# A change to a kernel

A Trainium2 kernel in raw Bass. Each change is traced through the code before it is run; then its result is given, and at the end why.

## The inputs

The reference program's inputs, by name, type and shape:

~~~text
x: float32 [3125, 128]
src: int32 [50000]
dst: int32 [50000]
edge_attr_64: float32 [50000, 64]
edge_type_6: int32 [50000]
L0_gnn_W1l: float32 [128, 128]
L0_gnn_b1: float32 [128]
L0_gnn_W1r: float32 [128, 128]
L0_gnn_W2l: float32 [128, 128]
L0_gnn_b2: float32 [128]
L0_gnn_W2r: float32 [128, 128]
L1_gnn_nw1: float32 [128, 128]
L1_gnn_nb1: float32 [128]
L1_gnn_nw2: float32 [128, 128]
L1_gnn_nb2: float32 [128]
L1_gnn_ew1: float32 [64, 128]
L1_gnn_eb1: float32 [128]
L1_gnn_ew2: float32 [128, 128]
L1_gnn_eb2: float32 [128]
L1_gnn_m0w1: float32 [384, 128]
L1_gnn_m0b1: float32 [128]
L1_gnn_m0w2: float32 [128, 128]
L1_gnn_m0b2: float32 [128]
L1_gnn_m1w1: float32 [384, 128]
L1_gnn_m1b1: float32 [128]
L1_gnn_m1w2: float32 [128, 128]
L1_gnn_m1b2: float32 [128]
L1_gnn_aw1: float32 [128, 128]
L1_gnn_ab1: float32 [128]
L1_gnn_aw2: float32 [128, 128]
L1_gnn_ab2: float32 [128]
L2_gnn_W_l: float32 [6, 128, 128]
L2_gnn_W_r: float32 [6, 128, 128]
L2_gnn_b: float32 [6, 128]
L2_gnn_emb: float32 [6, 128]
L2_gnn_gamma: float32 [128]
L2_gnn_beta: float32 [128]
L3_gnn_W: float32 [128, 128]
L3_gnn_b: float32 [128]
~~~

## The kernel

This version passes the check below. Parts that the changes do not touch are left out, as marked.

~~~python
from contextlib import ExitStack
import concourse.bass as bass
from concourse import mybir
from concourse.alu_op_type import AluOpType as ALU
F32 = mybir.dt.float32
I32 = mybir.dt.int32
ACT = mybir.ActivationFunctionType
AX_X = mybir.AxisListType.X
DVE_ENGINE = (mybir.EngineType.DVE,)
PE_ENGINE = (mybir.EngineType.PE,)
P = 128
N_NODES = 3125
N_EDGES = 50000
D = 128
D_EDGE = 64
TYPES = 6
EPS = 1e-5
NB = -(-N_NODES // P)
NPAD = NB * P
SORT_GROUPS = 7
SORT_BODY = 4 * SORT_GROUPS
EC = -(-N_EDGES // P // SORT_BODY) * SORT_BODY
SORT_ITERS = EC // SORT_BODY
EPAD = EC * P
NCH = -(-(N_EDGES + NB * (P - 1)) // P // 16) * 16
NS = NCH * P
BODY = 16
HALF = BODY // 2
PAIRS = BODY // 2
ITERS = NCH // BODY
# ... lines 31 to 36 stand in the diff
ACCW = D + TYPES
ARENA = 36800
GROUPS = -(-NB // 4)
assert NCH % BODY == 0 and NCH // 4 <= P
assert NCH * P >= N_EDGES + NB * (P - 1) - (P - 1)
WEIGHTS = [("w1l", D), ("w1r", D), ("w2l", D), ("w2r", D), ("nw1", D), ("nw2", D), ("aw1", D), ("aw2", D),
           ("ewa", D), ("ewb", D), ("ew2t", D), ("w3", D), ("m0w1", 3 * D), ("m0w2", D), ("m1w1", 3 * D), ("m1w2", D),
# ... lines 44 to 47 left out
def columns(parts):
    at, out = 0, {}
    for name, n in parts:
        out[name] = (at, at + n)
        at += n
    return out, at
# ... lines 54 to 56 left out
def gnn_kernel(nc, src, dst, etype, x, ea, wpack, rows, out):
    ctx = ExitStack()
    with ctx:
# ... lines 60 to 64 left out
        hb_dram = nc.dram_tensor("backward_messages", (2 * NS, HB), F32).ap()
# ... lines 66 to 69 left out
        blk_dram = nc.dram_tensor("chunk_blocks", (2, NCH), I32).ap()
# ... lines 71 to 81 left out
        iota128 = sb("iota128", [P, P])
# ... lines 83 to 95 left out
        blkrow = sb("block_of_chunk", [1, 2, NCH], I32)
# ... lines 97 to 107 left out
        gring = sb("gather_index_ring", [P, BODY], I32)
        pring = sb("scatter_index_ring", [P, BODY], I32)
        lane_row = sb("blank_slot_rows", [P, NCH])
# ... lines 111 to 128 left out
        ea_sb = take(SORT_BODY * D_EDGE).rearrange("p (g f) -> p g f", g=SORT_GROUPS)
# ... lines 130 to 132 left out
        hb_blank = take(HB)
        meta = onehot_b.rearrange("p b e -> p (b e)")[:, 0:NCH * FIELDS].rearrange("p (c r) -> p c r", r=FIELDS)
        top[0] = 0
        acc = take(NB * ACCW).rearrange("p (b f) -> p b f", b=NB)
        nodes = [take(NB * D).rearrange("p (b f) -> p b f", b=NB) for _ in range(4)]
        nA, nB, nC, nD = nodes
        gathered = take(PAIRS * 2 * 2 * D)
        gat_sb = gathered.rearrange("p (n k f) -> p n k f", n=PAIRS, k=2)
# ... lines 141 to 146 stand in the diff
        ot_sb = take(4 * 2 * P).rearrange("p (n f) -> p n f", n=4)
        pre = take(2 * 2 * (2 * D + 2)).rearrange("p (n k f) -> p n k f", n=2, k=2)
        hf_sb = take(2 * 2 * D).rearrange("p (n k f) -> p n k f", n=2, k=2)
        hb_sb = take(PAIRS * 2 * HB).rearrange("p (n k f) -> p n k f", n=PAIRS, k=2)
        e_sb = take(2 * HALF * D).rearrange("p (h c f) -> p h c f", h=2, f=D)
        hb_in = take(4 * 4 * HB).rearrange("p (q c r) -> p q c r", q=4, r=HB)
        c6 = take(2 * TYPES).rearrange("p (k t) -> p k t", k=2)
        def flat(node):
            return node.rearrange("p b f -> p (b f)")
        banks = [ctx.enter_context(nc.psum_tensor(f"bank{i}", [P, 512], F32)) for i in range(8)]
        tr_ps, pre_ps, sum_ps, back_ps = banks[0:2], banks[2:6], banks[6:8], banks[2:6]
# ... lines 158 to 171 left out
        ea_in = [sem(f"ea_in{g}") for g in range(SORT_GROUPS)]
        ea_turned = sem("ea_turned")
        ea_turned_out = sem("ea_turned_out")
        e_hid = sem("e_hid")
        e_hid_out = sem("e_hid_out")
        e_mm = sem("e_mm")
        rec_ready = sem("rec_ready")
# ... lines 179 to 190 left out
        counted = {"mm": 0, "act": 0, "dve": 0}
        class Stage:
            def __init__(self, groups, taker):
                self.groups, self.mm, self.out = groups, stage_mm, stage_out[taker]
                self.mm0, self.out0 = counted["mm"], counted[taker]
                counted["mm"] += groups
# ... lines 197 to 199 left out
        S = {name: Stage(groups, taker) for name, groups, taker in [
            ("xT", GROUPS, "act"), ("aggT", GROUPS, "act"), ("h1", GROUPS, "act"), ("h1T", GROUPS, "act"),
            ("agg2T", GROUPS, "act"), ("o0", GROUPS, "dve"), ("x1T", GROUPS, "act"), ("nh", GROUPS, "act"),
            ("emb", GROUPS, "act"),
            ("uw0", TABLE_GROUPS, "act"), ("accT0", GROUPS, "act"), ("new0", GROUPS, "dve"),
            ("ah0", GROUPS, "act"), ("emb0", GROUPS, "act"),
# ... lines 206 to 220 left out
        rec_out = [[sent_from[g]] for g in range(SORT_GROUPS - 1)] + [sent_from[SORT_GROUPS - 1:SORT_GROUPS + 1]]
        assert SORT_GROUPS + 1 == PAIRS
        def per_body(g):
            return 16 * 4 // len(rec_out[g])
        class Linear:
            def __init__(self, name, number, rows_dram, index, counts=False, weighted=False, stored=0):
# ... lines 227 to 231 left out
                self.gathered = gathered_into
                self.onehot = sem(name + "_onehot")
                self.mm = sem(name + "_mm")
                self.added = sem(name + "_added")
        class Message:
            def __init__(self, m, stored):
                self.m, self.stored = m, stored
                self.idx_ready, self.pos_ready = sem(f"m{m}_index_ready"), sem(f"m{m}_slots_ready")
                self.gathered, self.gathered0 = gathered_into, (2 + m) * PER_PASS
                self.sent = sent_from
                self.sent0 = [per_body(min(n, SORT_GROUPS - 1)) * SORT_ITERS + m * PER_PASS for n in range(PAIRS)]
                self.loaded = [sem(f"m{m}_loaded{h}") for h in range(2)]
                self.onehot = sem(f"m{m}_onehot")
                self.turned = sem(f"m{m}_turned")
                self.turned_out = sem(f"m{m}_turned_out")
                self.pre = sem(f"m{m}_pre")
                self.half = sem(f"m{m}_half_summed")
                self.summed = sem(f"m{m}_summed")
                self.relu = sem(f"m{m}_relu")
                self.mm = sem(f"m{m}_mm")
                self.added = sem(f"m{m}_added")
                self.c6 = sem(f"m{m}_c6")
                self.b_in = [sem(f"b{m}_in{q}") for q in range(4)]
                self.b_onehot = {who: sem(f"b{m}_onehot_{who}") for who in ("act", "pool", "dve")}
                self.b_squares = sem(f"b{m}_squares")
                self.b_mm = sem(f"b{m}_mm")
                self.b_added = sem(f"b{m}_added")
        HOT_BY = {"act": [0, 2, 4, 6], "pool": [1, 5], "dve": [3, 7]}
        def hot_count(who, i, n):
            return i * len(HOT_BY[who]) + (HOT_BY[who].index(n) + 1)
        pass_a = Linear("a", 0, x, srcidx, counts=True)
        pass_b = Linear("b", 1, h1_dram, srcidx, stored=16)
        layers = [Message(0, 48), Message(1, 80)]
        pass_c = Linear("c", 4, y_dram, yidx, weighted=True, stored=80)
        pass_d = Linear("d", 5, x3_dram, srcidx, stored=96)
# ... lines 267 to 277 stand in the diff
            sp.dma_start(key_i[:, 0, :], src).then_inc(keys_in, 16)
            sp.dma_start(key_i[:, 1, :], dst).then_inc(keys_in, 16)
            sp.dma_start(type_i, etype).then_inc(keys_in, 16)
            sp.dma_start(w_sb[:, :], wpack).then_inc(w_in, 16)
            sp.dma_start(r_sb[:, :], rows).then_inc(w_in, 16)
            for k, name in enumerate(SPREAD):
                a, b = R_AT[name]
                sp.dma_start(spread[:, k, :], rows[0:1, a:b].to_broadcast([P, D])).then_inc(w_in, 16)
            sp.wait_ge(blanks, 3)
            sp.dma_start(rec_by_lane, rec_blank.unsqueeze(1).to_broadcast([P, NCH, REC])).then_inc(blanks_out, 16)
# ... lines 288 to 291 left out
            for g in range(SORT_GROUPS):
                load_features(g, g * 4 * D_EDGE)
            sp.dma_start(hb_by_lane.rearrange("p (c r) -> p c r", r=HB),
                         hb_blank.unsqueeze(1).to_broadcast([P, NCH, HB])).then_inc(hb_blanks_out, 16)
            with sp.Fori(0, SORT_ITERS - 1) as i:
                for g in range(SORT_GROUPS):
                    sp.wait_ge(ea_turned, i * SORT_GROUPS + (g + 1))
                    load_features(g, (i + 1) * (SORT_BODY * D_EDGE) + g * 4 * D_EDGE)
            sp.wait_ge(map_ready, 2)
            for k in range(2):
                sp.dma_start(blk_dram[k].rearrange("(q c) -> q c", c=4),
                             ints[0:NCH // 4, k, 0:4]).then_inc(map_out, 16)
            sp.wait_ge(map_out, 32)
            sp.dma_start(blkrow[0:1, :, :], blk_dram.rearrange("(a k) c -> a k c", a=1)).then_inc(map_in, 16)
            for g in range(SORT_GROUPS):
                for sent in rec_out[g]:
                    sp.wait_ge(sent, per_body(g) * SORT_ITERS)
            for k in range(4):
                part = slice(k * NCH // 4, (k + 1) * NCH // 4)
# ... lines 311 to 316 left out
            for L in layers:
# ... lines 318 to 326 left out
                with sp.Fori(0, LASTI) as i:
                    for h in range(2):
                        sp.wait_ge(L.half, i * PAIRS + (4 * h + 4))
                        load_half(h, (i + 1) * BODY + h * HALF)
                for n in range(PAIRS):
                    sp.wait_ge(L.sent[n], L.sent0[n] + PER_PASS)
                def load_quad(q, col):
                    sp.dma_start(hb_in[:, q, :, :].rearrange("p c r -> p (c r)"),
                                 hb_by_lane[:, bass.ds(col, 4 * HB)]).then_inc(L.b_in[q], 16)
                for q in range(4):
# ... lines 337 to 343 stand in the diff
                sp.wait_ge(S["y"].out, S["y"].out0 + 2 * b + 2)
                sp.dma_start(y_v[:, b, :], y_ring[:, b % 8, :]).then_inc(y_out[b % 8], 16)
            sp.wait_ge(ready["hT"], 1)
            sp.dma_start(x3_dram.rearrange("(b p) f -> p b f", p=P), nA).then_inc(tables, 16)
            sp.wait_ge(out_done, 1)
            full = N_NODES // P
            sp.dma_start(out[0:full * P, :].rearrange("(b p) f -> p b f", p=P), nC[:, 0:full, :])\
# ... lines 351 to 354 left out
        def _(pool):
# ... lines 356 to 360 left out
            pool.iota(iota128[:, :], [[1, P]], base=0, channel_multiplier=0,
# ... lines 362 to 370 left out
            pool.iota(lane_row[:, :], [[1, NCH]], base=NS, channel_multiplier=NCH,
                      allow_small_or_imprecise_dtypes=True).then_inc(lane_rows, 1)
            pool.wait_ge(const_links, 4)
            pool.memset(rec_blank[:, EW + 1:EW + 2], -1.0).then_inc(blanks, 1)
            pool.memset(hb_blank[:, D:D + 1], -1.0).then_inc(blanks, 1)
            pool.affine_select(out=ident[:, :], in_=ident[:, :], compare_op=ALU.not_equal, fill=1.0,
                               base=0, pattern=[[-1, P]], channel_multiplier=1).then_inc(consts, 1)
            pool.affine_select(out=tri[:, :], in_=ones[:, :], compare_op=ALU.is_ge, fill=0.0,
                               base=-1, pattern=[[1, P]], channel_multiplier=-1).then_inc(consts, 1)
# ... lines 380 to 391 stand in the diff
                            out=rec_dram, out_offset=bass.IndirectOffsetOnAxis(ap=srow[:, e:e + 1], axis=0),
                            in_=staging[:, e, :], in_offset=None).then_inc(rec_out[g][e % len(rec_out[g])], 16)
            def gather(p, rows, n, wide):
                for k in range(2):
                    pool.indirect_dma_start(
                        out=gat_sb[:, n, k, 0:wide], out_offset=None, in_=rows,
                        in_offset=bass.IndirectOffsetOnAxis(ap=gring[:, 2 * n + k:2 * n + k + 1], axis=0))\
                        .then_inc(p.gathered[n], 16)
            def linear(p):
                if p.stored:
                    pool.wait_ge(tables, p.stored)
                def body(i, prev):
                    for n in range(PAIRS):
                        if n % 4 == 0:
# ... lines 406 to 412 stand in the diff
                with pool.Fori(0, LASTI) as j:
                    body(j + 1, j)
            def message(L):
                def send(n, i):
# ... lines 417 to 423 stand in the diff
                            out=hb_dram,
                            out_offset=bass.IndirectOffsetOnAxis(ap=pring[:, 2 * n + k:2 * n + k + 1], axis=0),
                            in_=hb_sb[:, n, k, :], in_offset=None).then_inc(L.sent[n], 16)
                def body(i, prev):
                    for n in range(PAIRS):
                        if n % 4 == 0:
# ... lines 430 to 436 stand in the diff
                            send(n - 3, i)
                        elif prev is not None:
                            send(n + 5, prev)
                pool.wait_ge(tables, L.stored)
                body(0, None)
                with pool.Fori(0, LASTI) as j:
                    body(j + 1, j)
# ... lines 444 to 458 stand in the diff
            linear(pass_b)
            for L in layers:
                message(L)
                onehots_by_source(L)
            for h in range(8):
                pool.wait_ge(y_out[h], 16 * len(range(h, NB, 8)))
# ... lines 465 to 467 left out
        def _(act):
            def evacuate(name, dst_t, func=ACT.Copy, bias=None):
                st = S[name]
                for g in range(GROUPS):
                    act.wait_ge(st.mm, st.mm0 + g + 1)
                    src_ps = banks[g % 4][:, 0:width(g)]
                    if bias is None:
                        act.activation(span(dst_t, g), src_ps, func).then_inc(st.out, 1)
                    else:
                        act.activation(span(dst_t, g), src_ps, func, bias=bias).then_inc(st.out, 1)
# ... lines 478 to 487 stand in the diff
                                              scale=-1.0, bias=hb_in[:, n // 2, 2 * (n % 2) + k, D:D + 1])
                    last.then_inc(L.b_squares, 1)
# ... lines 490 to 499 stand in the diff
                    for at in range(len(mine)):
                        squares(i, at)
                        if at:
                            relu_of(i, at - 1)
                    relu_of(i, len(mine) - 1)
            def norm(k):
# ... lines 506 to 510 left out
            act.wait_ge(consts, 8)
            act.wait_ge(w_in, 16 * (2 + len(SPREAD)))
            act.wait_ge(fold_mm, 1)
            for m in range(2):
                act.activation(wca[:, m, 0, :], W(f"m{m}w1", 2 * D, D), ACT.Copy)
                act.activation(wca[:, m, 1, :], W(f"m{m}w1", 0, D), ACT.Copy)
                act.activation(c_row[0:1, m, :], banks[1][0:1, 256 + m * D:256 + (m + 1) * D], ACT.Copy)
# ... lines 518 to 528 stand in the diff
                for g in range(SORT_GROUPS):
                    features_out(i, g)
                    hidden_out(i, g)
            evacuate("xT", nB)
            evacuate("aggT", nC)
            evacuate("h1", nD, ACT.Relu)
            evacuate("h1T", nB)
# ... lines 536 to 540 left out
            for L in layers:
                m = L.m
                st = S[f"uw{m}"]
                for g in range(st.groups):
                    n = min(2, NB - 2 * g)
                    act.wait_ge(st.mm, st.mm0 + g + 1)
                    act.activation(lt[:, 2 * g:2 * g + n, :].rearrange("p b f -> p (b f)"),
                                   banks[g % 4][:, 0:n * 2 * D], ACT.Copy).then_inc(st.out, 1)
                def turned_out(n, count):
                    act.wait_ge(L.turned, count + 1)
# ... lines 551 to 558 stand in the diff
                        .then_inc(L.relu, 1)
# ... lines 560 to 566 stand in the diff
                    relu(i, PAIRS - 1)
                onehots_by_source(L)
                evacuate(f"accT{m}", nB)
                evacuate(f"ah{m}", nB, ACT.Relu, W("ab1"))
                if m == 0:
                    evacuate("emb0", nD, ACT.Identity, W("ab2"))
            norm(1)
            evacuate("x2T", nB)
            st = S["y"]
            for b in range(NB):
                if b >= 8:
                    act.wait_ge(y_out[b % 8], 16 * (b // 8))
                for h, (lo, hi) in enumerate(((0, 4 * D), (4 * D, TYPES * D))):
                    act.wait_ge(st.mm, st.mm0 + 2 * b + h + 1)
# ... lines 581 to 589 left out
        def _(dve):
# ... lines 591 to 605 left out
            for key in range(2):
# ... lines 607 to 610 left out
                link(dve.tensor_tensor(hot, tmp_f[:, 0, :].unsqueeze(1).to_broadcast(shape),
                                       iota_b[:, :].unsqueeze(2).to_broadcast(shape), ALU.is_equal))
# ... lines 613 to 628 left out
                link(dve.tensor_tensor_scan(running.rearrange("p b e -> p (b e)"),
                                            ones[:, 0:1].to_broadcast(line),
# ... lines 631 to 639 left out
                link(dve.scalar_tensor_tensor(out=tmp_f[:, 0, :], in0=tmp_f[:, 1, :], scalar=float(NCH),
# ... lines 641 to 645 left out
                    dve.tensor_copy(rec_row, tmp_f[:, 0, :]).then_inc(ranked, 1)
                    dve.wait_ge(ranked, 1)
            def make_records(i, prev):
                for g in range(SORT_GROUPS):
                    if prev is not None:
                        for sent in rec_out[g]:
                            dve.wait_ge(sent, prev * per_body(g) + per_body(g))
# ... lines 653 to 659 stand in the diff
                    last.then_inc(rec_ready, 1)
            make_records(0, None)
            with dve.Fori(0, SORT_ITERS - 1) as j:
                make_records(j + 1, j)
            shape = [P, 4, NB - 1]
            cmp = running.rearrange("p b e -> p (b e)")[:, 0:4 * (NB - 1)].rearrange("p (c b) -> p c b", c=4)
            for key in range(2):
                link(dve.tensor_tensor(cmp, start[:, key, 1:NB].unsqueeze(1).to_broadcast(shape),
                                       chunk_no[:, :].unsqueeze(2).to_broadcast(shape), ALU.is_le))
# ... lines 669 to 678 left out
            mc_i = running.rearrange("p b e -> p (b e)")[:, 0:2 * NCH].bitcast(I32).rearrange("p (k c) -> p k c", k=2)
            mc_f = running.rearrange("p b e -> p (b e)")[:, 2 * NCH:5 * NCH].rearrange("p (k c) -> p k c", k=3)
# ... lines 681 to 683 left out
            dve.tensor_copy(dloc[:, 0:NCH], fields[:, 1, :])
            dve.tensor_copy(mc_f[:, 1, :], fields[:, 2, :])
            link(dve.tensor_copy(mc_f[:, 2, :], fields[:, 3, :]))
            every = slice(0, NCH)
# ... lines 688 to 690 left out
            link(dve.tensor_tensor(types1h[:, every, :], mc_f[:, 1, :].unsqueeze(2).to_broadcast([P, NCH, TYPES]),
                                   iota_t[:, :].unsqueeze(1).to_broadcast([P, NCH, TYPES]), ALU.is_equal))
# ... lines 693 to 697 left out
            link(dve.tensor_tensor(mc_f[:, 0, :], mc_f[:, 0, :], lane_row[:, :], ALU.mult))
            link(dve.tensor_tensor(mc_f[:, 2, :], mc_f[:, 2, :], mc_f[:, 0, :], ALU.add))
            dve.tensor_copy(posidx[:, every], mc_f[:, 2, :]).then_inc(sort_done, 1)
            dve.wait_ge(sort_done, 1)
            def clear(p):
                dve.memset(acc, 0.0).then_inc(acc_clear[p], 1)
                dve.wait_ge(acc_clear[p], 1)
# ... lines 705 to 715 stand in the diff
            def block_numbers(which, i):
                return nc.values_load_multi_w_load_instructions(
                    blkrow[0:1, which, bass.ds(i * BODY, BODY)], engines=DVE_ENGINE, min_val=0, max_val=NB - 1,
                    skip_runtime_bounds_check_because="a chunk's block is a count of at most NB - 1 blocks")[1]
            def linear(p):
                def hot(i, n):
                    for k in range(2):
                        col = i * BODY + (2 * n + k)
                        last = dve.tensor_scalar(onehot[:, n % 4, k, :], iota128[:, :], dloc[:, bass.ds(col, 1)],
                                                 cw[:, bass.ds(col, 1)] if p.weighted else None, ALU.is_equal,
# ... lines 726 to 732 stand in the diff
                clear(p)
                for h in range(2):
                    list_half(gring, p.index, h, h * HALF, p.idx_ready)
                hot(0, 0)
                with dve.Fori(0, ITERS) as i:
                    blks = block_numbers(1, i)
                    for n in range(PAIRS):
                        if n:
                            add(i, n - 1, blks)
                        if n == 4:
                            list_half(gring, p.index, 0, i * BODY + BODY, p.idx_ready)
# ... lines 744 to 750 stand in the diff
                        last = dve.tensor_scalar(onehot[:, n % 4, k, :], iota128[:, :],
                                                 dloc[:, bass.ds(i * BODY + (2 * n + k), 1)], None, ALU.is_equal)
                    last.then_inc(L.onehot, 1)
                def half_total(i, n):
# ... lines 755 to 761 stand in the diff
                                      gat_sb[:, n, :, :].rearrange("p k (d f) -> p k d f", d=2),
                                      e_sb[:, n // 4, c:c + 2, :].unsqueeze(2).to_broadcast([P, 2, 2, D]),
                                      ALU.add).then_inc(L.half, 1)
                def total(i, n):
                    dve.wait_ge(L.half, i * PAIRS + (n + 1))
                    dve.wait_ge(L.pre, i * PAIRS + (n + 1))
                    dve.tensor_tensor(pre[:, n % 2, :, 0:2 * D], pre[:, n % 2, :, 0:2 * D],
# ... lines 769 to 784 stand in the diff
                clear(L)
                for h in range(2):
                    list_half(gring, srcidx, h, h * HALF, L.idx_ready)
                list_half(pring, posidx, 0, 0, L.pos_ready)
                hot(0, 0)
                hot(0, 1)
                with dve.Fori(0, ITERS) as i:
                    blks = block_numbers(1, i)
                    half_total(i, 0)
                    for n in range(PAIRS):
# ... lines 795 to 800 left out
                        if n == 4:
                            list_half(gring, srcidx, 0, i * BODY + BODY, L.idx_ready)
                            for k in range(4, PAIRS):
                                dve.wait_ge(L.sent[k], i * 32 + L.sent0[k])
                            list_half(pring, posidx, 1, i * BODY + HALF, L.pos_ready)
                    add(i, PAIRS - 1, blks)
                    list_half(gring, srcidx, 1, i * BODY + (BODY + HALF), L.idx_ready)
# ... lines 808 to 823 stand in the diff
                with dve.Fori(0, ITERS) as i:
                    blks = block_numbers(0, i)
                    for n in range(PAIRS):
                        if n + 1 in HOT_BY["dve"]:
                            hot(i, n + 1)
# ... lines 829 to 835 stand in the diff
                link(dve.tensor_scalar(small[:, 0, :], small[:, 0, :], 1.0 / D, None, ALU.mult))
                dve.tensor_tensor(nD, nD, small[:, 0, :].unsqueeze(2).to_broadcast([P, NB, D]), ALU.subtract)\
                    .then_inc(norm_centred, 1)
                dve.wait_ge(norm_squared, k + 1)
                dve.tensor_reduce(small[:, 1, :], nE, AX_X, ALU.add).then_inc(norm_var, 1)
                dve.wait_ge(norm_std, k + 1)
                link(dve.reciprocal(small[:, 3, :], small[:, 2, :]))
                return dve.tensor_tensor(to, nD, small[:, 3, :].unsqueeze(2).to_broadcast([P, NB, D]), ALU.mult)
            def take_out(name, dst_t, add_t):
                st = S[name]
                for g in range(GROUPS):
                    dve.wait_ge(st.mm, st.mm0 + g + 1)
# ... lines 848 to 850 left out
            def over_features(t):
                return t.unsqueeze(2).to_broadcast([P, NB, D])
# ... lines 853 to 867 left out
            for L in layers:
# ... lines 869 to 871 left out
                link(dve.tensor_tensor(small[:, 4, :], indeg[:, :], acc[:, :, HB - 1], ALU.add))
                dve.tensor_tensor(nE, ident[:, :].unsqueeze(1).to_broadcast([P, NB, D]),
# ... lines 874 to 883 left out
            link(dve.tensor_tensor(nD, nD, spread[:, 2, :].unsqueeze(1).to_broadcast([P, NB, D]), ALU.mult))
            link(dve.tensor_tensor(nD, nD, spread[:, 3, :].unsqueeze(1).to_broadcast([P, NB, D]), ALU.add))
# ... lines 886 to 893 left out
        def _(pe):
            pe.wait_ge(consts, 8)
            pe.wait_ge(w_in, 16 * (2 + len(SPREAD)))
            for m in range(2):
# ... lines 898 to 901 left out
                last = pe.matmul(row, ones[0:1, 0:1], R(f"m{m}b1"), start=False, stop=True)
            last.then_inc(fold_mm, 1)
            for key in range(2):
                pe.wait_ge(rank_tot, key + 1)
                pe.matmul(banks[0][:, 0:NB], tri[:, :], small[:, 0, :], start=True, stop=True)
                pe.matmul(banks[0][:, 64:64 + NB], ones[:, :], small[:, 0, :], start=True, stop=True)\
                    .then_inc(rank_sum, 1)
            pe.wait_ge(ranked, 1)
# ... lines 910 to 929 stand in the diff
                                         hid_sb[:, g % 2, (2 * k + j) * P:(2 * k + j + 1) * P], we2[:, :],
                                         start=True, stop=True)
                last.then_inc(e_mm, 1)
            def sort_body(i, prev):
                for g in range(SORT_GROUPS):
                    features(i, g)
                    if g:
                        own_part(i, g - 1)
                    elif prev is not None:
                        own_part(prev, SORT_GROUPS - 1)
# ... lines 940 to 943 left out
            own_part(SORT_ITERS - 1, SORT_GROUPS - 1)
            def groups(name, emit):
                st = S[name]
                before = list(S).index(name) - 1
                if before >= 0:
                    last_stage = list(S.values())[before]
                    pe.wait_ge(last_stage.out, last_stage.end)
                for g in range(st.groups):
                    if g >= 4:
                        pe.wait_ge(st.out, st.out0 + g - 3)
                    emit(g, banks[g % 4]).then_inc(st.mm, 1)
            def turn(name, src_t):
                def emit(g, bank):
                    for j, b in enumerate(blocks_of(g)):
                        last = pe.transpose(bank[:, j * P:(j + 1) * P], src_t[:, b, 0:D], ident[:, :])
                    return last
# ... lines 960 to 963 left out
            def node_rows(name, parts, bias):
                def emit(g, bank):
                    for j, b in enumerate(blocks_of(g)):
                        o = bank[:, j * P:(j + 1) * P]
                        pe.matmul(o, ones[0:1, :], bias, start=True, stop=False)
                        for k, (in_t, weight) in enumerate(parts):
                            last = pe.matmul(o, in_t[:, b, :], weight, start=False, stop=k == len(parts) - 1)
                    return last
                groups(name, emit)
            def block_numbers(which, i):
                return nc.values_load_multi_w_load_instructions(
                    blkrow[0:1, which, bass.ds(i * BODY, BODY)], engines=PE_ENGINE, min_val=0, max_val=NB - 1,
                    skip_runtime_bounds_check_because="a chunk's block is a count of at most NB - 1 blocks")[1]
            def linear(p):
# ... lines 978 to 984 stand in the diff
                                pe.matmul(sum_ps[n % 2][:, k * 256 + D:k * 256 + ACCW], onehot[:, n % 4, k, :],
                                          types1h[:, bass.ds(i * BODY + (2 * n + k), 1), :]
                                          .rearrange("p a t -> p (a t)"), start=True, stop=True)
                            last = pe.matmul(sum_ps[n % 2][:, k * 256:k * 256 + D], onehot[:, n % 4, k, :],
                                             gat_sb[:, n, k, 0:D], start=True, stop=True)
                        last.then_inc(p.mm, 1)
# ... lines 991 to 1004 stand in the diff
                                         lt[:, bass.ds(blks[2 * n + k], 1), :].rearrange("p a f -> p (a f)"),
# ... lines 1006 to 1017 stand in the diff
                                      start=True, stop=True)
                        last = pe.matmul(sum_ps[n % 2][:, k * D:(k + 1) * D], onehot[:, n % 4, k, :],
                                         hf_sb[:, n % 2, k, :], start=True, stop=True)
                    last.then_inc(L.mm, 1)
                turned(0, 0)
                with pe.Fori(0, ITERS) as i:
                    blks = block_numbers(1, i)
                    for n in range(PAIRS):
                        turned(n + 1, i * PAIRS + (n + 1))
                        local_part(i, n, blks)
                        if n:
# ... lines 1029 to 1042 stand in the diff
            turn("xT", nA)
            linear(pass_a)
            pe.wait_ge(ready["aggT"], 1)
            turn("aggT", acc)
            pe.wait_ge(S["aggT"].out, S["aggT"].end)
            node_rows("h1", [(nC, W("w1l")), (nB, W("w1r"))], R("b1"))
            pe.wait_ge(S["h1"].out, S["h1"].end)
# ... lines 1050 to 1062 left out
            for L in layers:
                m = L.m
                def emit(g, bank):
                    for j in range(min(2, NB - 2 * g)):
# ... lines 1067 to 1071 left out
                        last = pe.matmul(o[:, 0:D], nD[:, 2 * g + j, :], wca[:, m, 0, :], start=True, stop=True)
                    return last
# ... lines 1074 to 1154 left out
~~~

## The check

Each version is built for the chip and then run in the instruction-level simulator with its race detector on. The run must end, and the outputs must be finite and agree with the reference within bounds. A version can fail by a data race, a semaphore race, a deadlock, NaN or inf, wrong values, a read of memory that it has not written, or a refusal by the build. The simulator fills memory that was never written with NaN and refuses most reads of bytes that still belong to an earlier tile.

## Change 1, to the kernel above

~~~diff
--- before.py
+++ after.py
@@ -31,6 +31,7 @@
 LASTI = ITERS - 1
 NCHX = NCH + BODY
 FIELDS = 4
+START = BODY
 EW = 2 * D
 REC = EW + FIELDS
 HB = D + 2
@@ -141,6 +142,8 @@
         nE = gathered[:, 0:NB * D].rearrange("p (b f) -> p b f", b=NB)
         table = take(NB * 2 * D)
         lt = table.rearrange("p (b f) -> p b f", b=NB)
+        back_hot = gathered[:, 0:PAIRS * 2 * P].rearrange("p (n k f) -> p n k f", n=PAIRS, k=2)
+        back_sq = gathered[:, PAIRS * 2 * P:2 * PAIRS * 2 * P].rearrange("p (n f) -> p n f", n=PAIRS)
         acc_odd = table[:, 0:NB * HB].rearrange("p (b f) -> p b f", b=NB)
         y_ring = table[:, 0:8 * TYPES * D].rearrange("p (n f) -> p n f", n=8)
         onehot = take(4 * 2 * P).rearrange("p (n k f) -> p n k f", n=4, k=2)
@@ -267,11 +270,11 @@
         acc_clear = {p: sem(f"clear{k}") for k, p in enumerate([pass_a, pass_b, *layers, pass_c, pass_d])}
         norm_centred, norm_squared = sem("norm_centred"), sem("norm_squared")
         norm_var, norm_std = sem("norm_var"), sem("norm_std")
-        start_at_one = [ea_turned_out, e_hid_out, rec_ready, e_hid, e_mm]
+        counters = [ea_turned_out, e_hid_out, rec_ready, e_hid, e_mm]
         for p in [pass_a, pass_b, pass_c, pass_d]:
-            start_at_one += [p.added, p.mm]
+            counters += [p.added, p.mm]
         for L in layers:
-            start_at_one += [L.added, L.mm, L.c6, L.relu, L.summed, L.turned_out, L.b_added, L.b_mm, L.b_onehot["act"]]
+            counters += [L.added, L.mm, L.c6, L.relu, L.summed, L.turned_out, L.b_added, L.b_mm, *L.b_onehot.values()]
         block = ctx.enter_context(nc.Block())
         @block.sync
         def _(sp):
@@ -337,7 +340,7 @@
                     load_quad(q, q * 4 * HB)
                 with sp.Fori(0, LASTI) as i:
                     for q in range(4):
-                        sp.wait_ge(L.b_mm, 1 + i * PAIRS + 2 * q + 2)
+                        sp.wait_ge(L.b_mm, START + i * PAIRS + 2 * q + 2)
                         load_quad(q, (i + 1) * (BODY * HB) + q * 4 * HB)
             y_v = y_dram.rearrange("(b p t) f -> p b (t f)", p=P, t=TYPES)
             for b in range(NB):
@@ -380,12 +383,12 @@
             pool.memset(small[:, 7, :], 1.0).then_inc(blanks, 1)
             def passed():
                 pool.sem_inc(waits_passed, 1)
-            for counter in start_at_one:
-                pool.sem_inc(counter, 1)
+            for counter in counters:
+                pool.sem_inc(counter, START)
             pool.wait_ge(blanks_out, 16)
             with pool.Fori(0, SORT_ITERS) as i:
                 for g in range(SORT_GROUPS):
-                    pool.wait_ge(rec_ready, 1 + i * SORT_GROUPS + (g + 1))
+                    pool.wait_ge(rec_ready, START + i * SORT_GROUPS + (g + 1))
                     passed()
                     for e in range(4 * g, 4 * g + 4):
                         pool.indirect_dma_start(
@@ -406,7 +409,7 @@
                             pool.wait_ge(p.idx_ready, i * 2 + (n // 4 + 1))
                             passed()
                         if prev is not None:
-                            pool.wait_ge(p.mm, 1 + prev * PAIRS + (n + 1))
+                            pool.wait_ge(p.mm, START + prev * PAIRS + (n + 1))
                             passed()
                         gather(p, p.rows, n, D)
                 body(0, None)
@@ -417,7 +420,7 @@
                     if n % 4 == 0:
                         pool.wait_ge(L.pos_ready, i * 2 + (n // 4 + 1))
                         passed()
-                    pool.wait_ge(L.relu, 1 + i * PAIRS + (n + 1))
+                    pool.wait_ge(L.relu, START + i * PAIRS + (n + 1))
                     passed()
                     for k in range(2):
                         pool.indirect_dma_start(
@@ -430,7 +433,7 @@
                             pool.wait_ge(L.idx_ready, i * 2 + (n // 4 + 1))
                             passed()
                         if prev is not None:
-                            pool.wait_ge(L.summed, 1 + prev * PAIRS + (n + 1))
+                            pool.wait_ge(L.summed, START + prev * PAIRS + (n + 1))
                             passed()
                         gather(L, uw_dram[L.m], n, 2 * D)
                         if n >= 3:
@@ -444,15 +447,15 @@
                 for n in range(5, PAIRS):
                     send(n, LASTI)
             def onehots_by_source(L):
-                pool.wait_ge(L.mm, 1 + NCH // 2)
+                pool.wait_ge(L.mm, START + NCH // 2)
                 pool.wait_ge(L.onehot, NCH // 2 + 2)
                 with pool.Fori(0, ITERS) as i:
                     for n in HOT_BY["pool"]:
                         pool.wait_ge(L.b_in[n // 2], i * 16 + 16)
-                        pool.wait_ge(L.b_mm, 1 + i * PAIRS + max(n - 3, 0))
+                        pool.wait_ge(L.b_mm, START + i * PAIRS + (n - 7))
                         passed()
                         for k in range(2):
-                            last = pool.tensor_scalar(onehot[:, n % 4, k, :], iota128[:, :],
+                            last = pool.tensor_scalar(back_hot[:, n, k, :], iota128[:, :],
                                                       hb_in[:, n // 2, 2 * (n % 2) + k, D:D + 1], None, ALU.is_equal)
                         last.then_inc(L.b_onehot["pool"], 1)
             linear(pass_a)
@@ -478,10 +481,10 @@
             def onehots_by_source(L):
                 mine = HOT_BY["act"]
                 def scratch(at, k):
-                    return ot_sb[:, at % 4, k * P:(k + 1) * P]
+                    return back_sq[:, at, k * P:(k + 1) * P]
                 def squares(i, at):
                     n = mine[at]
-                    act.wait_ge(L.b_onehot["act"], 1 + i * len(mine) + max(at - 3, 0))
+                    act.wait_ge(L.b_onehot["act"], START + i * len(mine) + (at - 3))
                     act.wait_ge(L.b_in[n // 2], i * 16 + 16)
                     for k in range(2):
                         last = act.activation(scratch(at, k), iota128[:, :], ACT.Square,
@@ -490,10 +493,10 @@
                 def relu_of(i, at):
                     n = mine[at]
                     act.wait_ge(L.b_squares, i * len(mine) + (at + 1))
-                    act.wait_ge(L.b_mm, 1 + i * PAIRS + max(n - 3, 0))
-                    act.activation(onehot[:, n % 4, :, :].rearrange("p k f -> p (k f)"), ot_sb[:, at % 4, :],
+                    act.wait_ge(L.b_mm, START + i * PAIRS + (n - 7))
+                    act.activation(back_hot[:, n, :, :].rearrange("p k f -> p (k f)"), back_sq[:, at, :],
                                    ACT.Relu, scale=-1.0, bias=ones[:, 0:1]).then_inc(L.b_onehot["act"], 1)
-                act.wait_ge(L.mm, 1 + NCH // 2)
+                act.wait_ge(L.mm, START + NCH // 2)
                 act.wait_ge(L.onehot, NCH // 2 + 2)
                 act.wait_ge(L.turned, NCH // 2 + 1)
                 with act.Fori(0, ITERS) as i:
@@ -518,11 +521,11 @@
             act.activation(we2[:, :], banks[1][:, 0:EW], ACT.Copy).then_inc(folded, 1)
             def features_out(i, g):
                 act.wait_ge(ea_turned, i * SORT_GROUPS + (g + 1))
-                act.wait_ge(e_hid, 1 + i * SORT_GROUPS + max(g - 1, 0))
+                act.wait_ge(e_hid, START + i * SORT_GROUPS + max(g - 1, 0))
                 act.activation(ea_t[:, g % 2, :], banks[g % 2][:, 0:2 * P], ACT.Copy).then_inc(ea_turned_out, 1)
             def hidden_out(i, g):
-                act.wait_ge(e_hid, 1 + i * SORT_GROUPS + (g + 1))
-                act.wait_ge(e_mm, 1 + i * SORT_GROUPS + max(g - 1, 0))
+                act.wait_ge(e_hid, START + i * SORT_GROUPS + (g + 1))
+                act.wait_ge(e_mm, START + i * SORT_GROUPS + max(g - 1, 0))
                 act.activation(hid_sb[:, g % 2, :], banks[2 + g % 2][:, :], ACT.Relu, bias=W("eb1"))\
                     .then_inc(e_hid_out, 1)
             with act.Fori(0, SORT_ITERS) as i:
@@ -551,8 +554,8 @@
                     act.activation(ot_sb[:, n % 4, :], tr_ps[n % 2][:, 0:2 * P], ACT.Copy)\
                         .then_inc(L.turned_out, 1)
                 def relu(i, n):
-                    act.wait_ge(L.summed, 1 + i * PAIRS + (n + 1))
-                    act.wait_ge(L.mm, 1 + i * PAIRS + max(n - 1, 0))
+                    act.wait_ge(L.summed, START + i * PAIRS + (n + 1))
+                    act.wait_ge(L.mm, START + i * PAIRS + (n - 1))
                     act.wait_ge(L.sent[n], i * 32 + L.sent0[n])
                     act.activation(hf_sb[:, n % 2, :, :], pre[:, n % 2, :, 0:D], ACT.Relu)
                     act.activation(hb_sb[:, n, :, :], pre[:, n % 2, :, D:2 * D + 2], ACT.Relu)\
@@ -560,7 +563,7 @@
                 turned_out(0, 0)
                 with act.Fori(0, ITERS) as i:
                     for n in range(PAIRS):
-                        act.wait_ge(L.mm, 1 + i * PAIRS + max(n - 2, 0))
+                        act.wait_ge(L.mm, START + i * PAIRS + (n - 2))
                         turned_out(n + 1, i * PAIRS + (n + 1))
                         if n:
                             relu(i, n - 1)
@@ -653,7 +656,7 @@
                     dve.tensor_copy(srow[:, 4 * g:4 * g + 4], rec_row[:, bass.ds(i * SORT_BODY + 4 * g, 4)])
                     dve.tensor_copy(staging[:, 4 * g:4 * g + 4, EW:REC].rearrange("p e r -> p r e"),
                                     fld[:, :, bass.ds(i * SORT_BODY + 4 * g, 4)])
-                    dve.wait_ge(e_mm, 1 + i * SORT_GROUPS + (g + 1))
+                    dve.wait_ge(e_mm, START + i * SORT_GROUPS + (g + 1))
                     for k in range(2):
                         last = dve.tensor_copy(staging[:, 4 * g + k:4 * g + 4:2, 0:EW],
                                                banks[4 + 2 * (g % 2) + k][:, :].rearrange("p (e f) -> p e f", e=2))
@@ -705,11 +708,11 @@
             def list_half(ring, index, h, col, done):
                 dve.tensor_copy(ring[:, h * HALF:(h + 1) * HALF], index[:, bass.ds(col, HALF)]).then_inc(done, 1)
             def add_chunk(p_added, count, blk, part, ps):
-                dve.wait_ge(p_added, 1 + count)
+                dve.wait_ge(p_added, START + count)
                 slot = acc[:, bass.ds(blk, 1), 0:part].rearrange("p a f -> p (a f)")
                 dve.tensor_tensor(slot, slot, ps, ALU.add).then_inc(p_added, 1)
             def add_pair(p_added, count, blk0, blk1, part, ps0, ps1):
-                dve.wait_ge(p_added, 1 + count)
+                dve.wait_ge(p_added, START + count)
                 for sums, blk, ps in ((acc, blk0, ps0), (acc_odd, blk1, ps1)):
                     slot = sums[:, bass.ds(blk, 1), 0:part].rearrange("p a f -> p (a f)")
                     dve.tensor_tensor(slot, slot, ps, ALU.add).then_inc(p_added, 1)
@@ -726,7 +729,7 @@
                                                  *([ALU.mult] if p.weighted else []))
                     last.then_inc(p.onehot, 1)
                 def add(i, n, blks):
-                    dve.wait_ge(p.mm, 1 + i * PAIRS + (n + 1))
+                    dve.wait_ge(p.mm, START + i * PAIRS + (n + 1))
                     for k in range(2):
                         add_chunk(p.added, i * BODY + (2 * n + k), blks[2 * n + k], p.width,
                                   sum_ps[n % 2][:, k * 256:k * 256 + p.width])
@@ -744,7 +747,7 @@
                         hot(i, n + 1)
                     add(i, PAIRS - 1, blks)
                     list_half(gring, p.index, 1, i * BODY + (BODY + HALF), p.idx_ready)
-                dve.wait_ge(p.added, 1 + NCH)
+                dve.wait_ge(p.added, START + NCH)
             def message(L):
                 def hot(i, n):
                     for k in range(2):
@@ -755,7 +758,7 @@
                     if n % 4 == 0:
                         dve.wait_ge(L.loaded[n // 4], i * 16 + 16)
                     dve.wait_ge(L.gathered[n], i * 32 + (L.gathered0 + 32))
-                    dve.wait_ge(L.relu, 1 + i * PAIRS + max(n - 1, 0))
+                    dve.wait_ge(L.relu, START + i * PAIRS + (n - 1))
                     dve.tensor_copy(pre[:, n % 2, :, 2 * D], sloc[:, bass.ds(i * BODY + 2 * n, 2)])
                     c = 2 * (n % 4)
                     dve.tensor_tensor(pre[:, n % 2, :, 0:2 * D].rearrange("p k (d f) -> p k d f", d=2),
@@ -769,16 +772,16 @@
                                       pre_ps[n % 4][:, :].rearrange("p (k f) -> p k f", k=2),
                                       ALU.add).then_inc(L.summed, 1)
                 def add(i, n, blks):
-                    dve.wait_ge(L.mm, 1 + i * PAIRS + (n + 1))
+                    dve.wait_ge(L.mm, START + i * PAIRS + (n + 1))
                     if L.m == 0:
-                        dve.wait_ge(L.c6, 1 + i * BODY + 2 * n)
+                        dve.wait_ge(L.c6, START + i * BODY + 2 * n)
                         dve.tensor_tensor(c6, sum_ps[n % 2][:, 256:256 + 2 * TYPES].rearrange("p (k t) -> p k t", k=2),
                                           types1h[:, bass.ds(i * BODY + 2 * n, 2), :], ALU.mult).then_inc(L.c6, 1)
                     for k in range(2):
                         add_chunk(L.added, i * BODY + (2 * n + k), blks[2 * n + k], D,
                                   sum_ps[n % 2][:, k * D:(k + 1) * D])
                     if L.m == 0:
-                        dve.wait_ge(L.c6, 1 + i * BODY + (2 * n + 1))
+                        dve.wait_ge(L.c6, START + i * BODY + (2 * n + 1))
                         dve.tensor_reduce(cw[:, bass.ds(i * BODY + 2 * n, 2)], c6, AX_X, ALU.add).then_inc(L.c6, 1)
                 for n in range(2):
                     dve.memset(pre[:, n, :, 2 * D + 1], 1.0)
@@ -808,16 +811,16 @@
                     for k in range(4):
                         dve.wait_ge(L.sent[k], i * 32 + (L.sent0[k] + 32))
                     list_half(pring, posidx, 0, i * BODY + BODY, L.pos_ready)
-                dve.wait_ge(L.added, 1 + NCH)
+                dve.wait_ge(L.added, START + NCH)
             def backward(L):
                 def hot(i, n):
                     dve.wait_ge(L.b_in[n // 2], i * 16 + 16)
                     c = 2 * (n % 2)
-                    dve.tensor_tensor(onehot[:, n % 4, :, :], iota128[:, :].unsqueeze(1).to_broadcast([P, 2, P]),
+                    dve.tensor_tensor(back_hot[:, n, :, :], iota128[:, :].unsqueeze(1).to_broadcast([P, 2, P]),
                                       hb_in[:, n // 2, c:c + 2, D:D + 1].to_broadcast([P, 2, P]),
                                       ALU.is_equal).then_inc(L.b_onehot["dve"], 1)
                 def add(i, n, blks):
-                    dve.wait_ge(L.b_mm, 1 + i * PAIRS + (n + 1))
+                    dve.wait_ge(L.b_mm, START + i * PAIRS + (n + 1))
                     add_pair(L.b_added, i * BODY + 2 * n, blks[2 * n], blks[2 * n + 1], HB,
                              back_ps[n % 4][:, 0:HB], back_ps[n % 4][:, 256:256 + HB])
                 link(dve.memset(acc_odd, 0.0))
@@ -829,7 +832,7 @@
                         if n:
                             add(i, n - 1, blks)
                     add(i, PAIRS - 1, blks)
-                dve.wait_ge(L.b_added, 1 + NCH)
+                dve.wait_ge(L.b_added, START + NCH)
                 link(dve.tensor_tensor(acc[:, :, 0:HB], acc[:, :, 0:HB], acc_odd[:, :, 0:HB], ALU.add))
             def norm(k, to):
                 link(dve.tensor_reduce(small[:, 0, :], nD, AX_X, ALU.add))
@@ -910,20 +913,20 @@
             pe.wait_ge(folded, 1)
             def features(i, g):
                 pe.wait_ge(ea_in[g], i * 16 + 16)
-                pe.wait_ge(ea_turned_out, 1 + i * SORT_GROUPS + max(g - 1, 0))
+                pe.wait_ge(ea_turned_out, START + i * SORT_GROUPS + max(g - 1, 0))
                 for k in range(2):
                     last = pe.transpose(banks[g % 2][:, k * P:(k + 1) * P],
                                         ea_sb[:, g, k * 2 * D_EDGE:(k + 1) * 2 * D_EDGE], ident[:, :])
                 last.then_inc(ea_turned, 1)
             def hidden(i, g):
-                pe.wait_ge(ea_turned_out, 1 + i * SORT_GROUPS + (g + 1))
-                pe.wait_ge(e_hid_out, 1 + i * SORT_GROUPS + max(g - 1, 0))
+                pe.wait_ge(ea_turned_out, START + i * SORT_GROUPS + (g + 1))
+                pe.wait_ge(e_hid_out, START + i * SORT_GROUPS + max(g - 1, 0))
                 pe.matmul(banks[2 + g % 2][:, 0:2 * P], W("ewa"), ea_t[:, g % 2, :], start=True, stop=True)
                 pe.matmul(banks[2 + g % 2][:, 2 * P:4 * P], W("ewb"), ea_t[:, g % 2, :], start=True, stop=True)\
                     .then_inc(e_hid, 1)
             def own_part(i, g):
-                pe.wait_ge(e_hid_out, 1 + i * SORT_GROUPS + (g + 1))
-                pe.wait_ge(rec_ready, 1 + i * SORT_GROUPS + max(g - 1, 0))
+                pe.wait_ge(e_hid_out, START + i * SORT_GROUPS + (g + 1))
+                pe.wait_ge(rec_ready, START + i * SORT_GROUPS + max(g - 1, 0))
                 for k in range(2):
                     for j in range(2):
                         last = pe.matmul(banks[4 + 2 * (g % 2) + k][:, j * EW:(j + 1) * EW],
@@ -978,7 +981,7 @@
                 with pe.Fori(0, ITERS) as i:
                     for n in range(PAIRS):
                         pe.wait_ge(p.onehot, i * PAIRS + (n + 1))
-                        pe.wait_ge(p.added, 1 + i * BODY + 2 * max(n - 1, 0))
+                        pe.wait_ge(p.added, START + i * BODY + 2 * (n - 1))
                         pe.wait_ge(p.gathered[n], i * 32 + (p.gathered0 + 32))
                         for k in range(2):
                             if p.counts:
@@ -991,14 +994,13 @@
             def message(L):
                 def turned(n, count):
                     pe.wait_ge(L.onehot, count + 1)
-                    if n:
-                        pe.wait_ge(L.turned_out, 1 + count - 1)
+                    pe.wait_ge(L.turned_out, START + (count - 1))
                     for k in range(2):
                         last = pe.transpose(tr_ps[n % 2][:, k * P:(k + 1) * P], onehot[:, n % 4, k, :], ident[:, :])
                     last.then_inc(L.turned, 1)
                 def local_part(i, n, blks):
-                    pe.wait_ge(L.turned_out, 1 + i * PAIRS + (n + 1))
-                    pe.wait_ge(L.summed, 1 + i * PAIRS + max(n - 3, 0))
+                    pe.wait_ge(L.turned_out, START + i * PAIRS + (n + 1))
+                    pe.wait_ge(L.summed, START + i * PAIRS + (n - 3))
                     for k in range(2):
                         last = pe.matmul(pre_ps[n % 4][:, k * 2 * D:(k + 1) * 2 * D],
                                          ot_sb[:, n % 4, k * P:(k + 1) * P],
@@ -1006,12 +1008,12 @@
                                          start=True, stop=True)
                     last.then_inc(L.pre, 1)
                 def sums(i, n, blks):
-                    pe.wait_ge(L.relu, 1 + i * PAIRS + (n + 1))
-                    pe.wait_ge(L.added, 1 + i * BODY + 2 * max(n - 1, 0))
+                    pe.wait_ge(L.relu, START + i * PAIRS + (n + 1))
+                    pe.wait_ge(L.added, START + i * BODY + 2 * (n - 1))
                     for k in range(2):
                         if L.m == 0:
                             if k == 0:
-                                pe.wait_ge(L.c6, 1 + i * BODY + 2 * max(n - 1, 0))
+                                pe.wait_ge(L.c6, START + i * BODY + 2 * (n - 1))
                             pe.matmul(sum_ps[n % 2][:, 256 + k * TYPES:256 + (k + 1) * TYPES],
                                       ot_sb[:, n % 4, k * P:(k + 1) * P],
                                       icnt[:, bass.ds(blks[2 * n + k], 1), :].rearrange("p a t -> p (a t)"),
@@ -1029,14 +1031,14 @@
                             sums(i, n - 1, blks)
                     sums(i, PAIRS - 1, blks)
             def backward(L):
-                pe.wait_ge(L.added, 1 + NCH)
+                pe.wait_ge(L.added, START + NCH)
                 with pe.Fori(0, ITERS) as i:
                     for n in range(PAIRS):
                         who = next(who for who in HOT_BY if n in HOT_BY[who])
-                        pe.wait_ge(L.b_onehot[who], (who == "act") + hot_count(who, i, n))
-                        pe.wait_ge(L.b_added, 1 + i * BODY + 2 * max(n - 3, 0))
+                        pe.wait_ge(L.b_onehot[who], START + hot_count(who, i, n))
+                        pe.wait_ge(L.b_added, START + i * BODY + 2 * (n - 3))
                         for k in range(2):
-                            last = pe.matmul(back_ps[n % 4][:, k * 256:k * 256 + HB], onehot[:, n % 4, k, :],
+                            last = pe.matmul(back_ps[n % 4][:, k * 256:k * 256 + HB], back_hot[:, n, k, :],
                                              hb_in[:, n // 2, 2 * (n % 2) + k, :], start=True, stop=True)
                         last.then_inc(L.b_mm, 1)
             pe.wait_ge(x_in, 16)
~~~

### Trace

1. Hunks in order.
- `START = BODY` = 16 is added.
- `back_hot` and `back_sq` are new views of `gathered`.
- `start_at_one` becomes `counters`, which now holds all three `L.b_onehot` semaphores. Pool raises each by 16 instead of 1.
- SP's `load_quad` wait takes the new base.
- Pool: `rec_ready`, `p.mm`, `L.relu`, `L.summed`, `L.mm` are rebased. Its backward one-hots go to `back_hot[:, n]` with `n - 7`.
- ACT: squares go to `back_sq[:, at]` with `at - 3`; its one-hots go to `back_hot` with `n - 7`. Message waits drop `max`. Sort waits keep `max`.
- DVE: adds, `half_total`, c6 and the end waits are rebased; backward `hot` writes `back_hot[:, n]`.
- PE: sort waits are rebased. `turned` always waits. `local_part`, `sums`, `linear` and `backward` drop `max`. `backward` reads `back_hot`.

2. Constants. N_EDGES + 25·127 = 53175, /128 gives 416 chunks: NCH = 416, ITERS = 26, PAIRS = 8. `gathered` is 8·2·2·128 = 4096 floats. `back_hot` takes 0:2048 as 8×2×128, and `back_sq` takes 2048:4096 as 8×256. The indices used are n ≤ 7 and at ≤ 3, so both stay inside. The views add no space.

3. Do negative offsets make a wait useless or illegal? The smallest is 16 + 0 − 7 = 9, so every target is positive. On trip 0 the targets 9 to 16 are met by Pool's single +16. Trip 1 must wait for real work, checked ring by ring below.

4. Backward one-hot ring, eight slots. Slot n was last read by matmul (i−1, n), after which `b_mm` is START + (i−1)·8 + n + 1 = START + 8i + n − 7. That is exactly the wait of Pool and ACT. At i=1, n=1 it is 18, after matmuls 0 and 1; at i=25, n=6 it is 215. DVE's `hot` has no `b_mm` wait of its own. `hot(i, 3)` comes after `add(i-1, 7)`, which waited for START + 8i, so the old reads of slots 3 and 7 are over. The same call order covers `hot(i, 7)`.

5. `back_sq` ring: slot at was read by `relu_of(i-1, at)`, count 4(i−1) + at + 1 = 4i + at − 3, the number in `squares`. Only the first four slots are used. `b_squares` still guards the write-to-read step on ACT.

6. Do late users of `gathered` collide with the new views? In the message pass, gather DMAs write `gat_sb` and DVE's `half_total` reads it. `total` waits for `L.half` and increments `L.summed`; ACT's `relu` waits for that; PE's `sums` waits for `L.relu` and increments `L.mm`. Pool and ACT wait for `L.mm` ≥ START + 208, the 8·26 pairs. DVE has itself waited for `L.gathered`, `L.half` and, at the end, `L.added`. The old bytes are therefore free for all three writers.

7. And afterwards? `nE` covers floats 0:3200, across both views. DVE writes it after `dve.wait_ge(L.b_added, START + NCH)`; its last `add` waited for all 208 `b_mm` counts, each behind the one-hots and the ACT read of `back_sq`. After layer 0 the next gathers wait for `tables` at 80, written after the layer's node update; after layer 1 Pool first waits for `y_out`. Parts of DVE's update are left out; the printed `nE` write stands after the `acc` use.

8. Does each backward slot get written before PE reads it? HOT_BY covers 0,2,4,6 / 1,5 / 3,7. PE waits for START + `hot_count`: trip 0 pair 0 needs ACT 17, pair 1 Pool 17, pair 3 DVE 17. All three now receive the +16 through `*L.b_onehot.values()`, so the bases match. Had pool or dve been left out, this would hang.

9. Are Pool's +16 increments ordered against the other engines' increments? Pool performs them before any gather. DVE's backward increments come after it waited for gathers issued later on the same queue; ACT and PE follow through `L.mm` and `L.added`. In the sort, ACT's first increment needs `e_hid` ≥ 16 and `ea_turned`; PE's `hidden` needs `ea_turned_out` ≥ 17. Each counter then has one producing engine. The largest printed target is 16 + 416 = 432. The Trainium skill's quick reference calls for compute semaphores to step by 1 and DMA ones by 16; its PSUM and DMA pages, however, concern completion updates. `sem_inc(counter, START)` is an explicit sequencer add, as step 1's was with value 1, so whether any limit applies to it is the remaining doubt here, not a fault shown by a line.

10. PSUM rings on PE. `sum_ps[n % 2]`: pair n−2 is read out at `added` = 2(n−1); at i=1, n=0 the target is 16 + 14 = 30, both adds of pair 6, and the bank is the same even one. DVE may still read pair 7 in the other bank. `c6` has two increments a pair and the same arithmetic. `pre_ps[n % 4]`: pair n−4 is freed at `summed` = n − 3; i=1, n=0 gives 16 + 5, pair 4, bank 2. `back_ps[n % 4]`: 2(n−3); i=1, n=0 gives 16 + 10, pair 4, again bank 2. No bank is met by two engines; this matters because a PSUM collision is per bank and quadrant in the Trainium skill's PSUM page.

11. `turned(n, count)` writes `tr_ps[n % 2]`, last read by `turned_out` of count−2, whose increment brings START + count − 1. The new wait at `turned(0, 0)` is 15, met by the initial 16: no hang. n = 8 is bank 0, and pair 6 was bank 0, consistent.

12. SBUF rings on ACT and DVE. `hf_sb[n % 2]` needs `mm` ≥ n − 1: at n=0 that is 8i − 1, pair 6, the right parity. `turned_out(n + 1)` writes `ot_sb[(n+1) % 4]`, last read by pair n−3, freed at `mm` = n − 2; at n=0, 8i − 2 is pair 5, slot 1. `pre[n % 2]` in `half_total` needs `relu` = n − 1, pair n−2. Its extra column writes touch only slot n % 2.

13. Sort rings: seven groups are odd, so slot parity restarts every trip. Group 0 follows group 6 in slot 0, and `max(g - 1, 0)` gives all 7 at g=0. These waits keep `max`, so dropping it wrongly there has not happened.

14. `hb_in` reload: SP waits for START + 8i + 2q + 2, both pairs of the quad. One-hot readers precede those matmuls. Deadlock: every loosened wait asks for less than before, and the rebased ones moved by the same 15 as their counters.

15. Stale bases? Printed waits on a listed counter all use START. DVE lines 795 to 800 and parts of PE are left out and not guessed.

16. Weighing: no failure follows from a printed line. The riskiest new access is the backward one-hot write into `gathered`, closed by `pool.wait_ge(L.mm, START + NCH // 2)` before and `START + i * PAIRS + (n - 7)` in the loop. The forecast is that the version passes, the doubt being the +16 add and the lines left out.

Verdict before the run: it passes the check (chance of passing: 88 in 100).

### Result

The version passed the check.

## Why change 1 passed

A near version failed with a data race:

~~~text
PsumBankConflict: PSUM bank conflict (core 0): PE WRITE(bank4) and the earlier DVE READ(bank4) both use PSUM bank 4, partitions 0-31, and nothing orders them: the earlier instruction is DVE instruction #83 and engine PE is only synchronized with DVE instructions through #80.
Prior Instruction I-2915 : DVE TensorCopy wait:S[e_mm]>=23 out=[dt.float32@arena_set+31378:[[36800, 128], [520, 2], [1, 256]]] in=[dt.float32@bank4_set:[[512, 128], [1, 512]]] 
[cut]
~~~

From that version to this one (the hunks that bear on the fault; 4 others are left out):

~~~diff
--- before.py
+++ after.py
@@ -927,5 +927,5 @@
             def own_part(i, g):
                 pe.wait_ge(e_hid_out, START + i * SORT_GROUPS + (g + 1))
-                pe.wait_ge(rec_ready, START + i * SORT_GROUPS + (g - 1))
+                pe.wait_ge(rec_ready, START + i * SORT_GROUPS + max(g - 1, 0))
                 for k in range(2):
                     for j in range(2):
~~~

The easiest place to break was the edge-feature ring in the sort. `SORT_GROUPS = 7` is odd, so with `g % 2` group 0 of a trip reuses the slot and banks of group 6, not of group 5. All seven groups of the trip before must be finished. `pe.wait_ge(rec_ready, START + i * SORT_GROUPS + max(g - 1, 0))` asks for that: at i=1, g=0 it is 16 + 7 = 23.

The near version wrote `(g - 1)`, giving 16 + 7 - 1 = 22, which covers only groups 0 to 5. The message names the DVE TensorCopy behind `S[e_mm]>=23`, which is i=0, g=6, reading bank4. PE may then write bank 4 in `own_part(1, 0)`: the conflict reported. The PE write is printed without an id, but the code allows this reading directly.

The 8-pair rings are even (8 is a multiple of 2 and 4), so there the bare offset names the right previous user. Example: `sum_ps` at i=1, n=0 waits for 16 + 14 = 30, both adds of pair 6, the same parity.

The deciding rule is in the code: the ring arithmetic. The message shows the checker enforcing bank exclusion. The Trainium skill's PSUM page says such a collision on one bank and quadrant is a hardware error on the chip. No chip was run.

The trace in hindsight. The forecast was right. Step 13 decided it: seven groups are odd, group 0 follows group 6 in slot 0, and `max(g - 1, 0)` gives all seven. Steps 4, 5 and 10 to 12 recount correctly for the even rings.

Two numbers are false. Step 9: "The largest printed target is 16 + 416 = 432"; `L.gathered[n]` is awaited at `i * 32 + (L.gathered0 + 32)`, at least 832 at i=25. Step 14: "moved by the same 15 as their counters"; the pool and dve `L.b_onehot` waits and counters moved by 16, from base 0 to START.

The pass settles step 9's doubt for the build and the simulator: `sem_inc` by 16 is accepted. On a chip it is not run. Step 7's order partly rested on left-out lines, as it said.

To carry over. When a clamp such as `max(g - 1, 0)` is dropped from a ring's wait inside a loop, check that the trip's item count is a multiple of the ring size; with 7 groups on 2 slots the bare offset lets the first group reuse a bank that the last group's reader still holds.
